# A change to a kernel

A Trainium2 kernel in raw Bass. Each change is traced through the code before it is run; then its result is given, and at the end why.

## The inputs

From the reference program:

~~~python
kernel_name = 'mk_macaron_d4_jaxref_r8_1ab274'
~~~

The reference program's inputs, by name, type and shape:

~~~text
L0_attn_x: float32 [1, 2048, 128]
L0_attn_w_qkv: float32 [128, 384]
L0_attn_w_out: float32 [128, 128]
L0_attn_pos_bias: float32 [44, 16]
L0_attn_scale_embed: float32 [44, 8]
L0_attn_if_gain: float32 [16]
L0_ffn_w_gate: float32 [352, 128]
L0_ffn_w_up: float32 [352, 128]
L0_ffn_w_down: float32 [128, 352]
L1_attn_wq: float32 [128, 128]
L1_attn_bq: float32 [128]
L1_attn_wk: float32 [128, 128]
L1_attn_bk: float32 [128]
L1_attn_wv: float32 [128, 128]
L1_attn_bv: float32 [128]
L1_attn_wo: float32 [128, 128]
L1_attn_bo: float32 [128]
L1_ffn_wqkv: float32 [2, 128, 1536]
L1_ffn_q_scale: float32 [2, 64]
L1_ffn_k_scale: float32 [2, 64]
L1_ffn_wo: float32 [2, 512, 128]
L1_ffn_ln_g: float32 [2, 128]
L1_ffn_ln_b: float32 [2, 128]
L1_ffn_w1: float32 [2, 128, 682]
L1_ffn_b1: float32 [2, 682]
L1_ffn_w2: float32 [2, 341, 128]
L1_ffn_b2: float32 [2, 128]
L2_attn_Wq: float32 [128, 128]
L2_attn_bq: float32 [128]
L2_attn_Wk: float32 [128, 128]
L2_attn_bk: float32 [128]
L2_attn_Wv: float32 [128, 128]
L2_attn_bv: float32 [128]
L2_attn_Wo: float32 [128, 128]
L2_attn_bo: float32 [128]
L2_ffn_w_router: float32 [8, 128]
L2_ffn_w1: float32 [128, 2048]
L2_ffn_w2: float32 [2048, 128]
L3_attn_Wq: float32 [128, 128]
L3_attn_bq: float32 [128]
L3_attn_Wk: float32 [128, 128]
L3_attn_bk: float32 [128]
L3_attn_Wv: float32 [128, 128]
L3_attn_bv: float32 [128]
L3_attn_Wp: float32 [128, 128]
L3_attn_bp: float32 [128]
L3_attn_rel_bias_table: float32 [32, 16]
L3_ffn_Wr: float32 [128, 8]
L3_ffn_br: float32 [8]
L3_ffn_W1: float32 [8, 128, 512]
L3_ffn_b1: float32 [8, 512]
L3_ffn_W2: float32 [8, 512, 128]
L3_ffn_b2: float32 [8, 128]
~~~

## The kernel

This version passes the check below. Parts that the changes do not touch are left out, as marked.

~~~python
from contextlib import ExitStack
import numpy as np
import concourse.bass as bass
from concourse import mybir
ALU = mybir.AluOpType
ACT = mybir.ActivationFunctionType
AXX = mybir.AxisListType.X
F32 = mybir.dt.float32
BF16 = mybir.dt.bfloat16
I32 = mybir.dt.int32
N = 2048
NT = 16
# ... lines 13 to 15 left out
NEG = -1.0e30
# ... lines 17 to 19 left out
def const_arrays():
# ... lines 21 to 41 left out
    first = np.where(k < 0, f(NEG), band).astype(f)
    c["c_band"] = np.concatenate([band, first], axis=1)
    half = np.arange(0, 64, 2, dtype=f)
    inv = (f(1) / np.power(f(10000), half / f(64))).astype(f)
    fr = np.arange(N, dtype=f)[:, None] * inv[None, :]
    base = (half + f(0.4 * 64)) / f(1.4 * 64)
# ... lines 48 to 62 left out
    copy = np.arange(128) // 8 % 4
    c["c_rep"] = np.stack([copy == 0, -1.0 * (copy >= 2), -1.0 * (copy % 2 == 1), copy > 0], 1).astype(f)
# ... lines 65 to 67 left out
    hot = np.zeros((32, 2, 384), f)
    neg = np.zeros((16, 2, 384), f)
    for y in range(383):
        for v, dl in ((0, 255 - y), (1, y - 127)):
            if dl >= 0:
                hot[bucket[dl], v, y] += 1
                hot[31, v, y] -= 1
            else:
                neg[:, v, y] = NEG
    c["c_hot"] = hot.reshape(32, 768)
    c["c_neg"] = neg.reshape(16, 768)
    return c
class Queue:
    def __init__(self, sem):
        self.sem, self.count, self.items, self.waited = sem, 0, [], {}
    def wait(self, *tokens):
        for t in tokens:
            if not t:
                continue
            if isinstance(t, list):
                self.wait(*t)
            elif self.waited.get(t[0].num, 0) < t[1]:
                self.waited[t[0].num] = t[1]
                self.items.append(lambda e, t=t: e.wait_ge(t[0], t[1]))
    def do(self, fn, *tokens):
        self.wait(*tokens)
        self.count += 1
        self.items.append(lambda e: fn(e).then_inc(self.sem, 1))
        return (self.sem, self.count)
    def now(self):
        return (self.sem, self.count) if self.count else None
    def tt(self, o, a, b, op, *w):
        return self.do(lambda e: e.tensor_tensor(o, a, b, op), *w)
# ... lines 101 to 104 left out
    def stt(self, o, a, s, b, op0, op1, *w):
        return self.do(lambda e: e.scalar_tensor_tensor(o, a, s, b, op0, op1), *w)
    def red(self, o, a, op, *w, neg=None, mag=None):
        return self.do(lambda e: e.tensor_reduce(o, a, AXX, op, negate=neg, apply_absolute_value=mag), *w)
    def copy(self, o, a, *w):
        return self.do(lambda e: e.tensor_copy(o, a), *w)
    def act(self, o, a, f, *w, bias=0.0, scale=1.0, acc=None):
        return self.do(lambda e: e.activation(o, a, f, bias=bias, scale=scale, accum_out=acc), *w)
    def fill(self, o, v, *w):
        return self.do(lambda e: e.memset(o, v), *w)
    def recip(self, o, a, *w):
        return self.do(lambda e: e.reciprocal(o, a), *w)
    def mm(self, parts, *w):
        def fn(e):
            for o, l, r, a, z in parts:
                last = e.matmul(o, l, r, start=a, stop=z, skip_group_check=True)
            return last
        return self.do(fn, *w)
# ... lines 123 to 129 left out
class DmaSem:
    def __init__(self, sem):
        self.sem, self.count = sem, 0
    def load(self, q, o, a, *w):
        q.wait(*w)
        self.count += 16
        q.items.append(lambda e: e.dma_start(o, a).then_inc(self.sem, 16))
        return (self.sem, self.count)
class Arena:
    def __init__(self, t, size):
        self.t, self.size, self.at = t, size, 0
    def f32(self, *shape, parts=128):
        n = int(np.prod(shape))
        a = self.t[0:parts, self.at:self.at + n]
        self.at += n + (n & 1)
        assert self.at <= self.size, ("arena", self.at, self.size)
        return shaped(a, shape)
    def bf16(self, *shape, parts=128):
        n = int(np.prod(shape))
        m = (n + 1) // 2
        a = self.t[0:parts, self.at:self.at + m].bitcast(BF16)
        self.at += m + (m & 1)
        assert self.at <= self.size, ("arena", self.at, self.size)
        return shaped(a[:, 0:n], shape)
# ... lines 154 to 159 left out
def bc(a, shape, *at):
    for x in at:
# ... lines 162 to 165 left out
def build(nc, I, out, scr):
    ctx = ExitStack()
    with ctx:
# ... lines 169 to 173 left out
        g.I, g.scr = I, scr
# ... lines 175 to 177 left out
        g.C = sb("C", 128 * 4 + 16 + 128)
        g.identb = ctx.enter_context(nc.sbuf_tensor("identb", [128, 128], BF16))
        g.st = shaped(sb("st", 96)[:, :], (NT, 6))
        g.mv = shaped(sb("mv", 32)[:, :], (NT, 2))
        g.rs = sb("rs", 16)
        g.half = sb("halves", 16)
        g.wr = Arena(sb("WR", 4200), 4200)
        g.ar = Arena(sb("AR", 41500), 41500)
        ps = ctx.enter_context(nc.psum_tensor("ps", [128, 4096], F32))
        g.ps = ps
# ... lines 188 to 193 stand in the diff
        g.d_x, g.d_c, g.d_w, g.d_out, g.d_scr, g.d_w2 = (
            DmaSem(sem(n)) for n in ("d_x", "d_c", "d_w", "d_out", "d_scr", "d_w2"))
        g.d_st = [DmaSem(sem("d_st%d" % i)) for i in range(2)]
        g.d_ms = [DmaSem(sem("d_ms%d" % i)) for i in range(4)]
        g.d_ps = [DmaSem(sem("d_ps%d" % i)) for i in range(4)]
        g.d_h, g.d_r, g.d_b = (DmaSem(sem(n)) for n in ("d_h", "d_r", "d_b"))
        g.t_x = g.d_x.load(S, g.X, I["L0_attn_x"])
        g.t_c = g.d_c.load(S, g.C[:, :], I["c_mats"])
        g.ident, g.anti, g.shift, g.carry = (g.C[:, 128 * i:128 * i + 128] for i in range(4))
        g.blk = g.C[:, 512:528]
        g.blk8 = g.C[:, 528:656]
        g.t_half = V.fill(g.half[:, :], -0.5)
        V.copy(g.identb[:, :], g.ident, g.t_c)
        barrier(g)
        stages = [l0_ffn, l0_attn, l0_ffn, l1_ffn, l1_attn, l1_ffn,
                  l2_ffn, l2_attn, l2_ffn, l3_ffn, l3_attn, l3_ffn]
        for stage in stages:
            g.ar.at = 0
            stage(g)
            barrier(g)
        t = g.d_out.load(S, out, g.X, g.V.now(), g.A.now(), g.G.now())
        S.wait(t, *[(d.sem, d.count) for d in [g.d_scr] + g.d_ps])
        block = ctx.enter_context(nc.Block())
        @block.vector
        def _(e):
# ... lines 219 to 221 left out
        def _(e):
# ... lines 223 to 225 left out
        def _(e):
# ... lines 227 to 229 left out
        def _(e):
# ... lines 231 to 233 left out
        def _(e):
            for f in S.items:
                f(e)
        assert max(q.count for q in (V, A, G, P, S)) < 60000
def barrier(g):
    tokens = [q.now() for q in (g.V, g.A, g.G, g.P)]
    for q in (g.V, g.A, g.G, g.P, g.S):
        q.wait(*tokens)
    g.free = [None] * 8
def statistics(g, src, c, *w):
    V, G = g.V, g.G
    ts = [V.do(lambda e, k=k: e.bn_stats(g.st[:, 4 * c + k, :], src[k]), *w) for k in range(4)]
    for k in range(4):
        t = V.do(lambda e, k=k: e.bn_aggr(g.mv[:, 4 * c + k, :], g.st[:, 4 * c + k, :]), ts[k])
    cols = slice(4 * c, 4 * c + 4)
    t = V.ts(g.rs[:, cols], g.mv[:, cols, 1], 1e-5, None, ALU.add, None, t)
    return G.tt(g.rs[:, cols], g.rs[:, cols], g.half[:, cols], ALU.pow, t, g.t_half)
def center(g, src, dst, c, t):
    return [g.V.ts(dst[k], src[k], g.mv[:, 4 * c + k, 0:1], g.rs[:, 4 * c + k:4 * c + k + 1], ALU.subtract, ALU.mult, t)
# ... lines 253 to 255 left out
def normalize(g, src, dst, *w):
# ... lines 257 to 260 left out
    def stat(c):
        return early[c] if c in early else statistics(g, four(src, c), c, *w)
    t = stat(0)
    for c in range(1, 5):
        n = stat(c) if c < 4 else None
        out += center(g, four(src, c - 1), four(dst, c - 1), c - 1, t)
        t = n
    return out
def turn(g, src, dst, ready, scale=None, bias=None, shifted=False, banks=(0, 1)):
    A, V, P = g.A, g.V, g.P
    out = []
    for c in range(4):
        b = banks[c % len(banks)]
        t = P.tr([(g.bank[b][:, 128 * k:128 * k + 128], src[:, 4 * c + k, :]) for k in range(4)],
                 g.ident, g.free[b], ready[4 * c:4 * c + 4])
        cols = slice(512 * c, 512 * c + 512)
        if shifted:
            a = A.act(dst[0:64, cols], g.bank[b][0:64, :], ACT.Copy, t)
            v = V.copy(dst[64:128, 512 * c + 1:512 * c + 513], g.bank[b][64:128, :], t)
            g.free[b] = [a, v]
            out.append([a, v])
        elif scale is not None:
            g.free[b] = A.act(dst[:, cols], g.bank[b], ACT.Identity, t, scale=scale, bias=bias)
            out.append(g.free[b])
        else:
            g.free[b] = A.act(dst[:, cols], g.bank[b], ACT.Copy, t)
            out.append(g.free[b])
    return out
def quant(g, dst, src, ng, m, *w):
    V, G = g.V, g.G
# ... lines 291 to 293 left out
    t = V.red(s, src, ALU.max, *w, mag=True)
    t1 = V.ts(r, s, (1.0 / 6.0) * (1.0 + 2.0 ** -22), 1e-12, ALU.mult, ALU.max, t)
    ts = V.ts(s, s, 1.0 / 6.0, 1e-12, ALU.mult, ALU.max, t)
    t = V.recip(r, r, t1)
    t = V.tt(a, src, bc(r, sh, 2), ALU.mult, t)
    t2 = V.stt(b, a, SPLIT, a, ALU.mult, ALU.subtract, t)
    t3 = g.A.act(c, a, ACT.Abs, t)
    t3 = V.ts(ai, c, 1.0, None, ALU.is_lt, None, t3)
    t2 = V.stt(b, a, SPLIT, b, ALU.mult, ALU.subtract, t2)
# ... lines 303 to 305 left out
def l0_ffn(g):
    V, A, G, P, S = g.V, g.A, g.G, g.P, g.S
    ar = g.ar
    if not g.l0_ready:
        g.l0_ready = True
        g.wr.at = 0
# ... lines 312 to 315 left out
        tz = V.fill(W[:, 0:768], 0.0)
# ... lines 317 to 324 left out
        for k in range(2):
            tp = P.tr([(g.bank[k][:, 128 * m:128 * m + min(128, 352 - 128 * m)], wq[0:min(128, 352 - 128 * m), 3 * k + m, :])
                       for m in range(3)], g.ident, t)
            A.act(g.wgu[:, 352 * k:352 * k + 352], g.bank[k][:, 0:352], ACT.Copy, tp)
        tp = P.tr([(g.bank[2][0:min(128, 352 - 128 * m), 128 * m:128 * m + 128],
                    W[:, 768 + 128 * m:768 + min(352, 128 * m + 128)]) for m in range(3)], g.ident)
        A.act(g.wdt[:, 0:2, :], g.bank[2][:, 0:256].rearrange("p (a b) -> p a b", a=2), ACT.Copy, tp)
        t = A.act(g.wdt[0:96, 2, :], g.bank[2][0:96, 256:384], ACT.Copy, tp)
# ... lines 333 to 336 left out
    m = [(ar.f32(88, 16), ar.f32(88, 16), ar.f32(88, 16), ar.f32(88), ar.f32(88)) for _ in range(1)]
    tn = normalize(g, g.X, g.XN, g.t_x)
    tx = []
    for c in range(4):
        x4 = g.XN[:, 4 * c:4 * c + 4, :].rearrange("p a (b k) -> p (a b) k", k=16)
        mm = [z[:, 0:32] for z in m[0]]
        t = quant(g, x4, x4, 32, mm, tn[4 * c:4 * c + 4], V.now())
# ... lines 344 to 349 left out
    def up(c):
        for k in range(4):
# ... lines 352 to 354 left out
            tg = P.mm([(g.bank[b][:, 0:352], lt, g.wgu[:, 0:352], True, True)], g.free[b], tT[c])
            tu = P.mm([(g.bank[b + 1][:, 0:352], lt, g.wgu[:, 352:704], True, True)], g.free[b + 1])
# ... lines 357 to 393 left out
def l0_attn(g):
    V, A, G, P, S = g.V, g.A, g.G, g.P, g.S
    ar = g.ar
    I = g.I
# ... lines 398 to 414 left out
    SM = ar.f32(4, NJ, 16)
    mx = ar.f32(4, 16)
    sm = ar.f32(4, 16)
    EP = ar.bf16(4, NJ, 3, 16)
# ... lines 419 to 436 left out
    tn = normalize(g, g.X, g.XN)
# ... lines 438 to 447 left out
    g.free[2] = g.free[3] = [g.free[2], g.free[3]]
# ... lines 449 to 452 left out
    def score_steps(c):
# ... lines 454 to 461 left out
        def gather(j, first, last):
            gr, b = j // 8, j // 8 % 2
# ... lines 464 to 472 left out
        for gr in range(6):
# ... lines 474 to 482 left out
    def soft_steps(c):
# ... lines 484 to 506 left out
        def split(k):
            t = G.tt(SM[:, k, :, :], SM[:, k, :, :], EP[:, k, :, 0, :], ALU.subtract, tkn[k])
            t1 = A.act(EP[:, k, :, 1, :], SM[:, k, :, :], ACT.Copy, t)
# ... lines 510 to 530 left out
    def value_steps(c):
        pair = {}
        def spread(j):
            b = 5 + j % 2
            t = P.mm([(g.bank[b], sel[:, j % 2, :], ET[:, c % 2, j // 2, :], True, True)], tet[c, j // 2],
                     g.free[b], tsel)
            s = j % NPR
            o = PAD + 512 * c - OFFS[j]
            pair[j] = V.tt(PV[s], g.bank[b], VT[:, o:o + 512], ALU.mult, t, pvf[s], tv, tq[:c + 1])
            g.free[b] = pair[j]
            if j == NJ - 1:
                etf[c % 2] = t
            if j % 2:
                pair[j] = G.tt(PV[s - 1], PV[s - 1], PV[s], ALU.add, pair[j], pair[j - 1])
                pvf[s] = pair[j]
# ... lines 546 to 571 left out
def weave(*lists):
    order = sorted((a + (b - a) * (i + 0.5) / len(x), k, i) for k, (x, a, b) in enumerate(lists) for i in range(len(x)))
    for _, k, i in order:
        lists[k][0][i]()
def l1_ffn(g):
    V, A, G, P, S = g.V, g.A, g.G, g.P, g.S
    ar = g.ar
    I = g.I
    tn = normalize(g, g.X, g.XN)
# ... lines 581 to 587 left out
    for l in range(2):
        ar.at = mark
        g.wr.at = 0
# ... lines 591 to 595 left out
        LG = g.wr.f32(2)
# ... lines 597 to 612 left out
        QK = ar.f32(3, 1024)
# ... lines 614 to 621 left out
        PB = ar.f32(3, 8, 192)
# ... lines 623 to 627 left out
        GS = ar.f32(2, 512)
# ... lines 629 to 662 left out
        def rotate(i):
# ... lines 664 to 666 left out
            for j in range(2):
                b, t, sq = tpr[i, j]
                src = g.bank[b].rearrange("p (h d) -> p h d", h=8)
# ... lines 670 to 679 left out
            t1 = G.tt(QK[:, q2, :], QK[:, q2, :], T2, ALU.add, ta)
# ... lines 681 to 694 left out
        def turn_k(i):
# ... lines 696 to 699 left out
            g.free[b] = tkt[i] = A.act(KTA[:, :, 64 + 128 * i:192 + 128 * i],
                                       g.bank[b].rearrange("p (a b) -> p a b", a=4), ACT.Copy, t)
        def place():
            return {h: g.bank[2 * (h % 2) + h // 4][:, 192 * (h // 2 % 2):192 * (h // 2 % 2) + 192] for h in range(8)}
        def scores(i):
# ... lines 705 to 708 left out
            for h in range(8):
                p = 64 * (h % 2)
                parts.append((where[h], QT[p:p + 64, i % 2, h // 2, :],
                              KTA[p:p + 64, h // 2, 128 * i:128 * i + 192], False, True))
            t = P.mm(parts, tqt[i], tkt[i], tkt.get(i - 1), last["s"], tband)
# ... lines 714 to 716 left out
            for o in range(2):
                t = V.red(nv[:, o], v[:, 2 * o:2 * o + 2], ALU.max, t, nbfree[i % 2], neg=True)
            t = V.tt(nb[:, i % 2, :], nb[:, i % 2, :], rn[:, i % 4, 0:8], ALU.mult, t, trn[i])
            tnb[i] = t
        def exps(i, heads):
            where = place()
            for h in heads:
                te[i] = A.act(PB[:, i % 3, h, :], where[h], ACT.Exp,
                              tnb[i], pbfree[i % 3], scale=rn[:, i % 4, h:h + 1], bias=nb[:, i % 2, h:h + 1],
# ... lines 726 to 733 left out
        def divide(i):
            t = V.recip(rs[:, i % 3, :], rs[:, i % 3, :], te[i])
            tp[i] = V.tt(PB[:, i % 3, :, :], PB[:, i % 3, :, :], bc(rs[:, i % 3, :], [128, 8, 192], 2), ALU.mult, t)
        def turn_weights(i, k):
            b = bank()
            t = P.tr([(g.bank[b][:, 128 * h:128 * h + 128], PB[:, i % 3, 4 * k + h, 64:192]) for h in range(4)],
                     g.ident, g.free[b], tp[i])
            g.free[b] = A.act(PT[:, 4 * k:4 * k + 4, :].rearrange("p a b -> p (a b)"), g.bank[b],
                              ACT.Copy, t, ptfree[0])
            tpt.setdefault(i, []).append(g.free[b])
            b = bank()
            t = P.tr([(g.bank[b][0:64, 128 * h:128 * h + 128], PB[:, i % 3, 4 * k + h, 0:64]) for h in range(4)],
                     g.ident, g.free[b])
            g.free[b] = V.copy(PTP[:, 4 * k:4 * k + 4, :].rearrange("p a b -> p (a b)"),
                               g.bank[b][0:64, :], t, ptfree[0])
            tpt[i].append(g.free[b])
# ... lines 750 to 754 left out
        def values(i):
# ... lines 756 to 758 left out
            for n in range(16):
                h = n // 4 * 2 + n % 2
                o = g.bank[b][64 * (h % 2):64 * (h % 2) + 64, 128 * (h // 2):128 * (h // 2) + 128]
                if n % 4 < 2:
                    parts.append((o, VS[:, i % 7, 64 * h:64 * h + 64], PT[:, h, :], True, False))
                else:
                    parts.append((o, VP[:, vp, 64 * h:64 * h + 64], PTP[:, h, :], False, True))
            t = P.mm(parts, g.free[b], tpt[i], tv[i], tv.get(i - 1), tz)
            ptfree[0] = vfree[i % 7] = vpfree[vp] = t
            g.free[b] = tot[i] = A.act(OT[:, i % 2, :, :].rearrange("p a b -> p (a b)"), g.bank[b], ACT.Copy, t,
                                       otfree[i % 2])
        def outward(i):
            b = bank()
            t = P.mm([(g.bank[b][:, 0:128], OT[:, i % 2, k, :], WO[:, k, :], k == 0, k == 3) for k in range(4)],
# ... lines 773 to 775 left out
        def shift(c):
            own = XF[:, 4 * c:4 * c + 4, :]
            to = [txo[i] for i in range(4 * c, 4 * c + 4)]
            txc[c] = G.copy(XC[:, c, :], XF[:, 4 * c + 3, 64:128], to)
            t1 = G.copy(H2[:, c % 2, :, 0:64], own[:, :, 0:64], to, h2free[c % 2])
# ... lines 781 to 784 left out
            if c:
                parts.append((o[:, 0, :], g.carry, XC[:, c - 1, :], False, True))
            tm = P.mm(parts, to, g.free[b], txc.get(c - 1))
            g.free[b] = t = A.act(H2[:, c % 2, :, 64:128], o, ACT.Copy, tm, h2free[c % 2])
            tb2[c] = G.tt(own, own, bc(B2, [128, 4, 128], 1), ALU.add, tm, txc[c], t1, tw)
            four = [H2[:, c % 2, k, :] for k in range(4)]
            th2[c] = center(g, four, four, c, statistics(g, four, c, t, t1))
        def turn_h(c):
# ... lines 793 to 796 left out
            g.free[b] = txt[c] = A.act(g.XT[:, 512 * c:512 * c + 512], g.bank[b], ACT.Identity, t, scale=LG[:, 0:1],
                                       bias=LG[:, 1:2])
        def up(c):
            tht[c] = []
            rh = g.XT[:, 512 * c:512 * c + 512]
            for m in range(3):
                r, n = min(128, 341 - 128 * m), (3 * c + m) % 2
                b1, b0 = bank(), bank()
                t1 = P.mm([(g.bank[b1][0:r, :], W1[:, 341 + 128 * m:341 + 128 * m + r], rh, True, True)], txt[c],
                          g.free[b1])
                t0 = P.mm([(g.bank[b0][0:r, :], W1[:, 128 * m:128 * m + r], rh, True, True)], g.free[b0])
                t1 = A.act(GS[0:r, n, :], g.bank[b1][0:r, :], ACT.Gelu, t1, gsfree[n], bias=B1[0:r, 3 + m:4 + m])
                g.free[b1] = t1
                t = V.stt(HT[0:r, c % 2, m, :], g.bank[b0][0:r, :], B1[0:r, m:m + 1], GS[0:r, n, :],
                          ALU.add, ALU.mult, t0, t1, htfree[c % 2])
                g.free[b0] = gsfree[n] = t
                tht[c].append(t)
        def down(c):
# ... lines 815 to 818 left out
            for k in range(4):
                for m in range(3):
                    r = min(128, 341 - 128 * m)
                    parts.append((g.bank[b][:, 128 * k:128 * k + 128], HT[0:r, c % 2, m, 128 * k:128 * k + 128],
                                  W2[0:r, m, :], m == 0, m == 2))
            htfree[c % 2] = t = P.mm(parts, tht[c], g.free[b])
            xs = XF[:, 4 * c:4 * c + 4, :].rearrange("p a b -> p (a b)")
            g.free[b] = t = V.tt(xs, g.bank[b], xs, ALU.add, t, tb2[c])
            if l == 1:
                txn[c] = V.stt(g.X[:, 4 * c:4 * c + 4, :], XF[:, 4 * c:4 * c + 4, :], 0.5,
# ... lines 829 to 831 left out
        order = ((proj_q, 0), (proj_k, 0), (rotate, 0), (scores, 3), (proj_v, 0), (divide, 4), (turn_k, 2),
# ... lines 833 to 835 left out
        for i in range(NT + 10):
            if i + 1 < NT:
                scale_rotation(i + 1)
            for step, lag in order:
# ... lines 840 to 846 left out
def attn8(g, pre, names, scale, causal):
    V, A, G, P, S = g.V, g.A, g.G, g.P, g.S
    ar = g.ar
    I = g.I
    W = ar.f32(6 if causal else 4, 128)
    bqk = ar.f32(4 if causal else 2)
    bvb = ar.f32(2, 128)
    MK = ar.f32(4)
# ... lines 855 to 857 left out
    g.d_w.load(S, MK, I["c_rep"])
    tw = g.d_w.load(S, bvb, I[pre + "bvo"])
    slots = 2 if causal else 4
    RC = ar.f32(2, 2048)
    REP = ar.f32(4, 128)
    QK = ar.f32(2, slots, 2048)
    MQK = ar.bf16(2, slots, 2048)
    HI = ar.bf16(4, 512)
    VV = ar.f32(NT, 16, 9)
    AO = g.XN
    MX = ar.f32(2, 4, 4, 4)
    MN = ar.f32(2, 4, 128)
    OT = ar.f32(2, 512)
# ... lines 871 to 926 stand in the diff
        cols = slice(512 * c, 512 * c + 512)
        t = P.mm([(g.bank[b], W[:, k, :], g.XT[:, cols], True, True)], g.free[b], tT[c], tw)
        if not causal:
            g.free[b] = trc[c, k] = A.act(RC[:, k, cols], g.bank[b], ACT.Identity, t, bias=bqk[:, k:k + 1])
            return
        t2 = P.mm([(g.bank[b + 1], W[:, 4 + k, :], g.XT[:, cols], True, True)], g.free[b + 1])
        g.free[b] = t = V.stt(RC[:, k, cols], g.bank[b], bqk[:, k:k + 1], ROT[:, 0, cols], ALU.add, ALU.mult, t, trot)
        g.free[b + 1] = t2 = V.stt(F2[:, k, :], g.bank[b + 1], bqk[:, 2 + k:3 + k], ROT[:, 1, cols], ALU.add, ALU.mult,
                                   t2, f2f[k])
        trc[c, k] = f2f[k] = G.tt(RC[:, k, cols], RC[:, k, cols], F2[:, k, :], ALU.add, t, t2)
    tsp = {}
    hif = [None] * 4
    nhi = [0]
    skf = [None] * slots
    def spread(gr, c, k, b):
        s, x = gr % slots, nhi[0] % 4
        nhi[0] += 1
        cols = slice(512 * c, 512 * c + 512)
        t = P.mm([(g.bank[b], REP[:, gr, :], RC[:, k, cols], True, True)], g.free[b], trc[c, k], trep)
        if k:
            A.act(QK[:, 1, s, cols], g.bank[b], ACT.Identity, t, tw, skf[s], scale=MK[:, 0:1], bias=MK[:, 3:4])
# ... lines 948 to 955 stand in the diff
        t = P.mm([(g.bank[b][:, 0:128], g.XT[:, 128 * i:128 * i + 128], W[:, 2, :], True, True)], g.free[b], tT[i // 4])
        g.free[b] = V.tt(VV[:, i, :, 0:8], g.bank[b][:, 0:128].rearrange("p (h d) -> p h d", h=16),
                         bvb[:, 0, :].rearrange("p (h d) -> p h d", h=16), ALU.add, t, tw, tov)
        tvv.append(g.free[b])
    O = 4
    stages = [(gr, qc) for gr in range(4) for qc in range(4)]
    last_kt = [4 * qc + 3 if causal else NT - 1 for gr, qc in stages]
    mxf, mnf, otf = ([None] * 2 for _ in range(3))
    pbf = [None] * 4
    tm, te, tot, tmx = {}, {}, {}, {}
    ring = [0]
    def spare():
        b = 5 + ring[0] % 3
        ring[0] += 1
        return b
    def keys_of(n, st):
# ... lines 972 to 977 stand in the diff
        w = min(512, keys_of(n, st) - 512 * kc)
        lo, hi = max(128 * (i - 1), 512 * kc), min(128 * (i + 1), 512 * kc + w)
        near = causal and hi > lo
        out = []
        for h in (2 * half, 2 * half + 1):
            b = spare()
            t = P.mm([(g.bank[b][:, 0:w], MQK[32 * h:32 * h + 32, 0, s, 128 * i:128 * i + 128],
                       MQK[32 * h:32 * h + 32, 1, s, 512 * kc:512 * kc + w], True, not near)],
                     g.free[b], tsp[gr, qc, 0], [tsp[gr, c, 1] for c in range((512 * kc + w + 511) // 512)])
            bias = (g.bank[b][:, lo - 512 * kc:hi - 512 * kc], antib,
                    HBB[:, 3, 4 * gr + h, lo - 128 * (i - 1):hi - 128 * (i - 1)], False, True) if near else None
            out.append((n, h, st, kc, w, b, bias, t))
        return out
    def max_near(units):
        parts = [u[6] for u in units if u[6]]
        if parts:
            P.mm(parts, thb)
    def max_reduce(units, t=None):
        for n, h, st, kc, w, b, _, own in units:
            g.free[b] = V.red(MX[:, n % 2, h, st, kc:kc + 1], g.bank[b][:, 0:w], ALU.max, t or own, mxf[n % 2])
    def max_close(n):
        q, nk = n % 2, (stages[n][1] + 1 if causal else 4)
        o = MN[:, q, :, 8:128:32].rearrange("p i h -> p h i")
        tmx[n] = mxf[q] = V.red(o, MX[:, q, :, :, 0:nk], ALU.max, V.now(), mnf[q], tmn, neg=True)
    def max_rows(n):
        gr, qc = stages[n]
        q, s, b = n % 2, gr % slots, spare()
        mnf[q] = P.tr([(g.bank[b][:, 128 * i:128 * i + 128], MN[:, q, i, :]) for i in range(4)], g.ident, tmx[n], g.free[b])
        x = QK[:, 0, s, 512 * qc:512 * qc + 512]
        g.free[b] = tm[n] = V.tt(x, x, g.bank[b], ALU.add, mnf[q], tsp[gr, qc, 0])
    def score_pair(n, kt, u):
        gr, qc = stages[n]
        s, lo, b = gr % slots, low(n, kt), 2 * u
        near = []
        a, z = max(128 * kt, 512 * qc), min(128 * kt + 256, 512 * qc + 512)
        parts = []
        for k in range(2):
            h = 2 * u + k
            parts.append((g.bank[b + k][:, lo:512], QK[32 * h:32 * h + 9, 1, s, 128 * kt:128 * kt + 128],
                          QK[32 * h:32 * h + 9, 0, s, 512 * qc + lo:512 * qc + 512], True, not (causal and z > a)))
            if causal and z > a:
                near += [(g.bank[b + k][:, a - 512 * qc:z - 512 * qc], antib,
                          HBB[:, m, 4 * gr + h, a - 128 * kt:z - 128 * kt], False, m == 2) for m in range(3)]
        return P.mm(parts, g.free[b], g.free[b + 1], tm[n], tsp[gr, kt // 4, 1]), near
    def exp_pair(n, kt, u, t):
        b, x, lo = 2 * u, (2 * kt + u) % 4, low(n, kt)
        src = g.ps[:, 512 * b:512 * b + 1024].rearrange("p (a b) -> p a b", a=2)[:, :, lo:512]
        dst = PB[:, x, :].rearrange("p (a b) -> p a b", a=2)[:, :, lo:512]
        te[n, kt, u] = g.free[b] = g.free[b + 1] = A.act(dst, src, ACT.Exp, t, pbf[x], thb, scale=scale)
    def value_step(n, kt):
        gr, lo = stages[n][0], low(n, kt)
        x = 2 * kt % 4
        parts = [(g.bank[O][32 * h:32 * h + 9, lo:512], VV[:, kt, 4 * gr + h, :],
                  PB[:, x + h // 2, 512 * (h % 2) + lo:512 * (h % 2) + 512], kt == 0, kt == last_kt[n])
                 for h in range(4)]
        t = P.mm(parts, te[n, kt, 0], te[n, kt, 1], g.free[O] if kt == 0 else None, tvv, tov)
        pbf[x] = pbf[x + 1] = t
        if kt == last_kt[n]:
            q = n % 2
            if stages[n][1] == 3:
                skf[gr % slots] = t
            g.free[O] = tot[n] = A.act(OT[:, q, :], g.bank[O], ACT.Copy, t, otf[q])
    def finish(n):
        gr, qc = stages[n]
        q, b = n % 2, spare()
# ... lines 1043 to 1047 left out
        g.free[b] = V.tt(AO[:, 4 * qc:4 * qc + 4, 32 * gr:32 * gr + 32].rearrange("p i (h d) -> p i h d", h=4),
                         v[:, :, :, 0:8], bc(RD[:, q, :, :], [128, 4, 4, 8], 3), ALU.mult, t)
    steps = [(n, kt) for n in range(16) for kt in range(last_kt[n] + 1)]
    area = [(512 - low(n, kt)) / 512.0 for n, kt in steps]
    begin, at = {}, 0.0
    for (n, kt), a in zip(steps, area):
        begin.setdefault(n, at)
        at += a
    units = [(n, st, kc) for n in range(16) for st in range(4) for kc in range((keys_of(n, st) + 511) // 512)]
    full, cum = {}, 0.0
    upto = []
    for n, st, kc in units:
        cum += min(512, keys_of(n, st) - 512 * kc) / 512.0
        upto.append(cum)
# ... lines 1062 to 1064 left out
    def target(p):
        need = [(begin[n] - MARGIN, full[n]) for n in range(16)]
        x = full[15]
        for (p0, f0), (p1, f1) in zip(need, need[1:]):
            if p < p1:
                x = f0 + max(0.0, (p - p0) / (p1 - p0)) * (f1 - f0)
                break
        return max(x, min(p + lead, full[0] + 1.5 * p)) + 1e-6
    done = [0, 0]
    rows_due, fin_due = [], []
    def next_pairs(half, limit, most):
        out = []
        while done[half] < len(units) and upto[done[half]] <= limit and len(out) < most:
            n, st, kc = units[done[half]]
            out += [(n, half, st, kc)]
            done[half] += 1
        return out
    def closed():
        k = min(done)
        n = units[k][0] if k < len(units) else 16
# ... lines 1085 to 1140 stand in the diff
            if pk == last_kt[pn]:
# ... lines 1142 to 1149 stand in the diff
        finish(fin_due.pop(0))
    finish(15)
    tao = [V.now()] * NT
    tb = G.tt(g.X, g.X, bc(bvb[:, 1, :], [128, NT, 128], 1), ALU.add, tw, tn)
    tT = turn(g, AO, g.XT, tao)
    for c in range(4):
        b = 2 + c % 2
        t = P.mm([(g.bank[b][:, 128 * k:128 * k + 128], g.XT[:, 512 * c + 128 * k:512 * c + 128 * k + 128], W[:, 3, :],
                   True, True) for k in range(4)], tT[c], g.free[b])
        xs = g.X[:, 4 * c:4 * c + 4, :].rearrange("p a b -> p (a b)")
        g.free[b] = V.tt(xs, g.bank[b], xs, ALU.add, t, tb)
# ... lines 1161 to 1165 left out
def l2_attn(g):
    V, A, G, P, S = g.V, g.A, g.G, g.P, g.S
    ar = g.ar
    I = g.I
# ... lines 1170 to 1179 left out
    KV = ar.f32(2, 256)
# ... lines 1181 to 1185 left out
    tn = normalize(g, g.X, g.XN)
    tT = turn(g, g.XN, g.XT, tn)
    to = G.fill(VO[:, :, 128:130], 1.0)
    tq = []
    for c in range(4):
        b = 2 + c % 2
        t = P.mm([(g.bank[b], W[:, 0, :], g.XT[:, 512 * c:512 * c + 512], True, True)], tT[c], g.free[b], tw)
        g.free[b] = A.act(QT[:, 512 * c:512 * c + 512], g.bank[b], ACT.Relu, t, bias=bq[:, 0:1])
        tq.append(g.free[b])
    kvf = [None, None]
    tk = []
    for i in range(NT):
        b = 4 + i % 2
        t = P.mm([(g.bank[b][:, 0:256], g.XT[:, 128 * i:128 * i + 128],
                   W[:, 1:3, :].rearrange("p a b -> p (a b)"), True, True)], g.free[b], tT[i // 4])
        t1 = V.tt(KV[:, i % 2, 0:128], g.bank[b][:, 0:128], bb[:, 0, :], ALU.add, t, kvf[i % 2])
        t2 = V.tt(VO[:, i, 0:128], g.bank[b][:, 128:256], bb[:, 1, :], ALU.add)
        g.free[b] = t2
        for k in range(2):
            t = V.ts(KS[:, i, k, :], KV[:, i % 2, 0:128], 0.0, sc[:, i, k:k + 1], ALU.max, ALU.mult, t1)
        kvf[i % 2] = t
        tk += [t, t2]
    for k in range(2):
        t = P.mm([(g.bank[6 + k][:, 0:129], KS[:, i, k, :], VO[:, i, 0:129], i == 0, i == NT - 1) for i in range(NT)],
# ... lines 1210 to 1214 left out
    for i in range(NT):
        b = 2 + i % 2
        q = i % 2
        t = P.mm([(g.bank[b][:, 0:288], QT[:, 128 * i:128 * i + 128], R4.rearrange("p a b -> p (a b)"), True, True)],
                 g.free[b], tq, tr4)
        t = V.ts(T1[:, q, :], g.bank[b][:, 0:144], sc[:, i, 0:1], None, ALU.mult, None, t, tf[q])
        t = V.stt(T3[:, q, :], g.bank[b][:, 144:288], sc[:, i, 1:2], T1[:, q, :], ALU.mult, ALU.add, t)
        g.free[b] = t
# ... lines 1223 to 1225 left out
                 bc(T3[:, q, 128:144], [128, 16, 8], 2), ALU.mult, t, tT)
        tf[q] = t
        tao.append(t)
    tb = G.tt(g.X, g.X, bc(bb[:, 2, :], [128, NT, 128], 1), ALU.add, tn, tw)
    g.P.wait(tk)
    tT = turn(g, g.XN, g.XT, tao)
    for c in range(4):
        b = 4 + c % 2
        t = P.mm([(g.bank[b][:, 128 * k:128 * k + 128], g.XT[:, 512 * c + 128 * k:512 * c + 128 * k + 128], W[:, 3, :],
                   True, True) for k in range(4)], tT[c], g.free[b])
# ... lines 1236 to 1241 stand in the diff
    I = g.I
    pre = "L2f_" if top2 else "L3f_"
    W1 = ar.f32(8, nf * 128)
    W2 = ar.f32(8, nf, 128)
    WR = ar.f32(8)
    BR = ar.f32(8)
    LT = ar.f32(2, 8, 8)
    g.d_w.load(S, WR, I[pre + "wr"])
    g.d_w.load(S, BR, I[pre + "br"]) if not top2 else None
    tw = g.d_w.load(S, LT, I["c_lt"])
    if not top2:
        B1 = ar.f32(8, nf)
        B2 = ar.f32(128, parts=8)
# ... lines 1255 to 1260 stand in the diff
    HT = ar.f32(nf, 2048)
    L = ar.f32(NT, 8)
    L2 = ar.f32(NT, 8)
    m = ar.f32(NT)
    BE = ar.f32(NT, 64)
    TM = ar.f32(NT, 64)
    tn = normalize(g, g.X, g.XN)
    tT = turn(g, g.XN, g.XT, tn)
    t = P.mm([(g.bank[2][:, 8 * i:8 * i + 8], g.XT[:, 128 * i:128 * i + 128], WR, True, True) for i in range(NT)],
             tT, tw, g.free[2])
    lg = g.bank[2][:, 0:128].rearrange("p (i e) -> p i e", e=8)
    if top2:
        t = V.copy(L, lg, t)
    else:
        t = V.tt(L, lg, bc(BR, [128, NT, 8], 1), ALU.add, t, tw)
    g.free[2] = t
    s8, s88 = [128, NT, 8], [128, NT, 8, 8]
    t = V.red(m, L, ALU.max, t)
    t = V.tt(L, L, bc(m, s8, 2), ALU.subtract, t)
# ... lines 1280 to 1293 left out
    if top2:
        t = V.stt(L2, L2, 1.5, L, ALU.is_lt, ALU.mult, tr)
        t = V.red(m, L2, ALU.add, t)
        t = V.recip(m, m, t)
        t = V.ts(m, m, 0.5, None, ALU.mult, None, t)
        tg = V.tt(L2, L2, bc(m, s8, 2), ALU.mult, t)
    else:
        t = V.tt(BE, BE, bc(LT[:, 1, :, :].rearrange("p a b -> p (a b)"), [128, NT, 64], 1), ALU.add, tr)
        for i in range(NT):
            t2 = V.tt(tm[:, i], be[:, i], pj[:, i], ALU.mult, t)
        t2 = V.red(BE[:, :, 0:8], TM.rearrange("p i (e j) -> p i e j", e=8), ALU.add, t2, t)
        t3 = V.ts(BE[:, :, 8:16], L2, 0.5, None, ALU.is_lt, None, t)
        t = V.ts(BE[:, :, 0:8], BE[:, :, 0:8], 0.8, None, ALU.is_lt, None, t2)
# ... lines 1307 to 1312 stand in the diff
    for e in range(8):
        for c in range(4):
            th = []
            for m1 in range(nf):
                b = n % 4
                n += 1
                t = P.mm([(g.bank[b], W1[:, e, 128 * m1:128 * m1 + 128], g.XT[:, 512 * c:512 * c + 512], True, True)],
                         g.free[b], tw2)
                o = HT[:, m1, 512 * c:512 * c + 512]
                if top2:
                    t = A.act(o, g.bank[b], ACT.Gelu, t, hf.get((m1, c)))
                elif m1 % 2 or e == 0:
                    t = A.act(o, g.bank[b], ACT.Relu, t, hf.get((m1, c)), bias=B1[:, e, m1:m1 + 1])
# ... lines 1326 to 1328 left out
                th.append(t)
# ... lines 1330 to 1334 left out
    if not top2:
        for c in range(4):
# ... lines 1337 to 1339 left out
            g.free[b] = A.act(GT[:, 512 * c:512 * c + 512], g.bank[b][0:8, :], ACT.Copy, t)
            t = g.free[b]
            b = 6 + c % 2
            t = P.mm([(g.bank[b][:, 128 * k:128 * k + 128], GT[:, 512 * c + 128 * k:512 * c + 128 * k + 128], B2,
# ... lines 1344 to 1347 left out
def moe_down(g, what, HT, W2, L2, nf, hf, tg, txs):
# ... lines 1349 to 1351 left out
    for k in range(4):
        for m1 in range(nf):
            parts.append((g.bank[b][:, 128 * k:128 * k + 128], HT[:, m1, 512 * c + 128 * k:512 * c + 128 * k + 128],
                          W2[:, e, m1, :], m1 == 0, m1 == nf - 1))
    t = g.P.mm(parts, th, g.free[b])
    for m1 in range(nf):
        hf[(m1, c)] = t
    for k in range(4):
        i = 4 * c + k
        txs[i] = g.V.stt(g.X[:, i, :], g.bank[b][:, 128 * k:128 * k + 128], L2[:, i, e:e + 1], g.X[:, i, :],
                         ALU.mult, ALU.add, t, tg, txs[i])
    g.free[b] = txs[4 * c + 3]
# ... lines 1364 to 1369 left out
def lay_out(x):
# ... lines 1371 to 1374 left out
    for k in ("L0_attn_w_qkv", "L0_attn_w_out", "L0_ffn_w_gate", "L0_ffn_w_up", "L0_ffn_w_down",
              "L1_ffn_wqkv", "L1_ffn_wo", "L1_ffn_w1", "L1_ffn_w2", "L3_attn_rel_bias_table"):
# ... lines 1377 to 1393 left out
    for pre, src, names, tr in (("L1a_", "L1_attn_", ("wq", "wk", "wv", "wo"), True),
                                ("L3a_", "L3_attn_", ("Wq", "Wk", "Wv", "Wp"), False),
                                ("L2a_", "L2_attn_", ("Wq", "Wk", "Wv", "Wo"), True)):
        for d, n in zip(("wq", "wk", "wv", "wo"), names):
            w = a[src + n]
            o[pre + d] = np.ascontiguousarray(w.T) if tr else w
            if src == "L3_attn_" and d in ("wq", "wk"):
                o[pre + d + "r"] = np.ascontiguousarray(w[:, half8])
        bo = a[src + ("bp" if src == "L3_attn_" else "bo")]
        if pre == "L2a_":
            o[pre + "bq"] = np.ascontiguousarray(np.stack([a[src + "bq"], a[src + "bq"]], 1))
            o[pre + "bb"] = rep(np.stack([a[src + "bk"], a[src + "bv"], bo], 0))
        else:
            b4 = [a[src + "bq"], a[src + "bk"]]
            if src == "L3_attn_":
                b4 += [v[half8] for v in b4]
            o[pre + "bqk"] = np.ascontiguousarray(np.stack(b4, 1))
            o[pre + "bvo"] = rep(np.stack([a[src + "bv"], bo], 0))
# ... lines 1412 to 1422 left out
def program(nc, arrays):
    named, I = {}, {}
    for name, v in arrays.items():
        named["in_" + name] = v
        I[name] = nc.dram_tensor("in_" + name, v.shape, mybir.dt.from_np(v.dtype), kind="ExternalInput").ap()
    out = nc.dram_tensor("out_0", (128, NT, 128), F32, kind="ExternalOutput").ap()
    scr = {"parts": nc.dram_tensor("scr_parts", (2, 3, 128, 2048), BF16, kind="Internal").ap(),
           "bias": nc.dram_tensor("scr_bias", (16, 768), F32, kind="Internal").ap()}
    build(nc, I, out, scr)
# ... lines 1432 to 1440 left out
~~~

## The check

Each version is built for the chip and then run in the instruction-level simulator with its race detector on. The run must end, and the outputs must be finite and agree with the reference within bounds. A version can fail by a data race, a semaphore race, a deadlock, NaN or inf, wrong values, a read of memory that it has not written, or a refusal by the build. The simulator fills memory that was never written with NaN and refuses most reads of bytes that still belong to an earlier tile. The race detector takes semaphore waits and drains, with what follows from them, as order. Queue order serves between TensorE's matmuls and transposes, except in the row-tile case below; on another engine it does not order a compute instruction's write after an earlier compute instruction's read, whatever the distance. It also counts as data races, when nothing orders them, two engines on one PSUM bank and 32-partition quadrant, reads included; two matmuls from different row tiles of one tiling mode into one bank and quadrant; and two Pool instructions in which different Q7 cores both read or both write the same 16 partitions, the cores being counted from each operand's start partition. A wait on an engine's compute instruction covers its earlier compute instructions. Most reads of SBUF or PSUM bytes last written under another tensor's name are refused, padding included.

## Change 1, to the kernel above

~~~diff
--- before.py
+++ after.py
@@ -188,6 +188,7 @@
         g.bank = [ps[:, 512 * b:512 * b + 512] for b in range(8)]
         g.free = [None] * 8
         g.early = {}
+        g.near_bias = None
         V, A, G, P, S = (Queue(sem(n)) for n in ("s_dve", "s_act", "s_pool", "s_pe", "s_sp"))
         g.V, g.A, g.G, g.P, g.S = V, A, G, P, S
         g.l0_ready = False
@@ -871,56 +872,24 @@
     RD = ar.f32(2, 4, 4)
     thb = None
     if causal:
-        HBB = ar.bf16(4, 16, 256)
+        HBB, thb = g.near_bias
         antib = ar.bf16(128)
         V.copy(antib, g.anti)
         F2 = ar.f32(2, 512)
-        HB = ar.f32(16, 256)
+        f2f = [None, None]
         g.wr.at = 0
         ROT = g.wr.f32(2, 2048)
         trot = g.d_r.load(S, ROT, I["c_rot8"])
-    PB = HB.rearrange("p a b -> p (a b)").rearrange("p (a b) -> p a b", a=4) if causal else ar.f32(4, 1024)
+    PB = ar.f32(4, 1024)
+    assert not causal or ar.at <= 41500 - 8192
     tmn = G.fill(MN.rearrange("p a b c -> p (a b c)"), 0.0)
     trep = None
     for gr in range(4):
         one = g.ident[:, 32 * gr:32 * gr + 32].rearrange("p (h d) -> p h d", h=4)
         trep = G.copy(REP[:, gr, :].rearrange("p (h n d) -> p h n d", h=4, n=4), bc(one, [128, 4, 4, 8], 2))
-    tov = G.fill(VV[:, :, :, 8:9], 1.0) if not causal else None
+    tov = G.fill(VV[:, :, :, 8:9], 1.0)
     tn = normalize(g, g.X, g.XN)
     tT = turn(g, g.XN, g.XT, tn)
-    if causal:
-        xn = VV.rearrange("p a b c -> p (a b c)")
-        hot, neg, tab = xn[0:32, 0:768], xn[0:16, 768:1536], xn[0:32, 1536:1552]
-        g.d_b.load(S, hot, I["c_hot"])
-        g.d_b.load(S, neg, I["c_neg"])
-        t = g.d_b.load(S, tab, I["L3_attn_rel_bias_table"])
-        t0 = P.mm([(g.bank[6][0:16, 0:384], tab, hot[:, 0:384], True, True)], t, g.free[6])
-        t1 = P.mm([(g.bank[7][0:16, 0:384], tab, hot[:, 384:768], True, True)], g.free[7])
-        t0 = V.tt(neg[:, 0:384], neg[:, 0:384], g.bank[6][0:16, 0:384], ALU.add, t0)
-        t1 = V.tt(neg[:, 384:768], neg[:, 384:768], g.bank[7][0:16, 0:384], ALU.add, t1)
-        g.free[6], g.free[7] = t0, t1
-        t = g.d_scr.load(S, g.scr["bias"], neg, t0, t1)
-        S.wait(t)
-        tov = G.fill(VV[:, :, :, 8:9], 1.0, t)
-        src = g.scr["bias"]
-        def load_bias(v, t):
-            for h in range(16):
-                ap = bass.AP(src.tensor, src.offset + h * 768 + v * 384, [[1, 128], [1, 256]])
-                tl = g.d_h.load(S, HB[:, h, :], ap, t)
-            return tl
-        tl = load_bias(0, None)
-        f2f = [None, None]
-    def bias_part(n):
-        nonlocal thb, tl
-        if n == 0:
-            thb = A.act(HBB[:, 3, :, :], HB, ACT.Copy, tl)
-            tl = load_bias(1, thb)
-        elif n == 1:
-            tl = A.act(HBB[:, 0, :, :], HB, ACT.Copy, tl)
-            tl = V.tt(HB, HB, HBB[:, 0, :, :], ALU.subtract, tl)
-        else:
-            tl = A.act(HBB[:, 1, :, :], HB, ACT.Copy, tl)
-            thb = V.tt(HBB[:, 2, :, :], HB, HBB[:, 1, :, :], ALU.subtract, tl)
     trc = {}
     def compact(c, k):
         b = 2 * k
@@ -948,8 +917,11 @@
         else:
             A.act(QK[:, 0, s, cols], g.bank[b], ACT.Copy, t, tw, skf[s], scale=MK[:, 0:1])
         t = A.act(HI[:, x, :], g.bank[b], ACT.Copy, hif[x])
-        g.free[b] = hif[x] = tsp[gr, c, k] = V.stt(MQK[:, k, s, cols], HI[:, x, :], MK[:, 1 + k:2 + k], g.bank[b],
-                                                   ALU.mult, ALU.add, t)
+        return gr, c, k, b, x, t
+    def spread_low(gr, c, k, b, x, t):
+        s = gr % slots
+        g.free[b] = hif[x] = tsp[gr, c, k] = V.stt(MQK[:, k, s, 512 * c:512 * c + 512], HI[:, x, :], MK[:, 1 + k:2 + k],
+                                                   g.bank[b], ALU.mult, ALU.add, t)
     tvv = []
     def project_v(i):
         b = 5 + i % 3
@@ -972,6 +944,10 @@
         return 128 * (4 * stages[n][1] + st + 1) if causal else N
     def low(n, kt):
         return max(0, 128 * (kt - 4 * stages[n][1])) if causal else 0
+    def is_near(n, half, st, kc):
+        i = 4 * stages[n][1] + st
+        w = min(512, keys_of(n, st) - 512 * kc)
+        return causal and min(128 * (i + 1), 512 * kc + w) > max(128 * (i - 1), 512 * kc)
     def max_pair(n, half, st, kc):
         gr, qc = stages[n]
         s, i = gr % slots, 4 * qc + st
@@ -1085,56 +1061,77 @@
         while len(tmx) < n:
             rows_due.append(len(tmx))
             max_close(len(tmx))
-    extra = []
+    def step_products(n, kt, goal):
+        pairs = [next_pairs(half, goal, 3) for half in (1, 0)]
+        order = [p[i] for i in range(3) for p in pairs if i < len(p)]
+        first = max_pair(*order[0]) if order else []
+        t0, near0 = score_pair(n, kt, 0)
+        t1, near1 = score_pair(n, kt, 1)
+        rest = order[1:]
+        late = any(u[6] for u in first)
+        if not late:
+            max_reduce(first)
+            while rest and not is_near(*rest[0]):
+                max_reduce(max_pair(*rest.pop(0)))
+        else:
+            max_near(first)
+            tn = P.now()
+        if near0:
+            t0 = P.mm(near0, thb)
+            t1 = P.mm(near1, thb)
+        if late:
+            max_reduce(first, tn)
+        exp_pair(n, kt, 0, t0)
+        exp_pair(n, kt, 1, t1)
+        for x in rest:
+            pair = max_pair(*x)
+            max_near(pair)
+            max_reduce(pair, P.now())
+    extra, half_done = [], []
     V.fill(g.bank[O], 0.0, g.free[O])
     g.free[O] = V.now()
-    for c in range(4):
-        for k in range(2):
-            compact(c, k)
-        if causal and c < 3:
-            bias_part(c)
+    for c in range(5):
         if c >= 1:
-            spread(0, c - 1, 0, 1 if not causal else 5)
-            spread(0, c - 1, 1, 3 if not causal else 6)
-    spread(0, 3, 0, 1 if not causal else 5)
-    spread(0, 3, 1, 3 if not causal else 6)
+            for k in range(2):
+                half_done.append(spread(0, c - 1, k, 5 + k))
+        if c < 4:
+            for k in range(2):
+                compact(c, k)
+        while half_done:
+            spread_low(*half_done.pop(0))
     for i in range(NT):
         project_v(i)
     todo = [(gr, c, k) for gr in range(1, slots) for c in range(4) for k in (1, 0)]
     ne = 0
     goal = target(0.0)
-    while upto[done[1]] <= goal:
+    while todo or half_done or upto[done[1]] <= goal:
+        was, half_done = half_done, []
+        for _ in range(2 if len(todo) > 8 else 1):
+            if todo:
+                half_done.append(spread(*todo.pop(0), ne % 4))
+                ne += 1
         for half in (0, 1):
             for x in next_pairs(half, goal, 1):
                 u = max_pair(*x)
                 max_near(u)
                 max_reduce(u, P.now())
-        closed()
+        for x in was:
+            spread_low(*x)
         if rows_due:
             max_rows(rows_due.pop(0))
-        if todo:
-            spread(*todo.pop(0), ne % 4)
-            ne += 1
-    while todo:
-        spread(*todo.pop(0), ne % 4)
-        ne += 1
+        closed()
+    while rows_due:
+        max_rows(rows_due.pop(0))
     p = 0.0
     for j, (n, kt) in enumerate(steps):
-        goal = target(p + area[j])
-        for u in range(2):
-            t, near = score_pair(n, kt, u)
-            for x in next_pairs(1 - u, goal, 3):
-                pair = max_pair(*x)
-                max_near(pair)
-                max_reduce(pair, P.now() if causal else None)
-            if near:
-                P.mm(near, thb)
-            exp_pair(n, kt, u, P.now() if causal else t)
+        step_products(n, kt, target(p + area[j]))
         if rows_due:
             max_rows(rows_due.pop(0))
         closed()
         if fin_due:
             finish(fin_due.pop(0))
+        elif extra:
+            spread_low(*spread(*extra.pop(0), spare()))
         if j >= 1:
             pn, pk = steps[j - 1]
             value_step(pn, pk)
@@ -1142,8 +1139,6 @@
                 fin_due.append(pn)
                 if slots == 2 and stages[pn][1] == 3 and stages[pn][0] + 2 < 4:
                     extra += [(stages[pn][0] + 2, c, k) for c in range(4) for k in (1, 0)]
-        if extra and j % 2:
-            spread(*extra.pop(0), spare())
         p += area[j]
     value_step(*steps[-1])
     if fin_due:
@@ -1236,6 +1231,37 @@
         xs = g.X[:, 4 * c:4 * c + 4, :].rearrange("p a b -> p (a b)")
         g.free[b] = V.tt(xs, g.bank[b], xs, ALU.add, t, tb)
         settled(g, c, g.free[b])
+def near_bias(g):
+    V, G, P, S = g.V, g.G, g.P, g.S
+    top = Arena(g.ar.t, 41500)
+    top.at = 41500 - 8192 - 4096 - 1552
+    xn = top.f32(1552)
+    HB = top.f32(16, 256)
+    HBB = top.bf16(4, 16, 256)
+    hot, neg, tab = xn[0:32, 0:768], xn[0:16, 768:1536], xn[0:32, 1536:1552]
+    g.d_b.load(S, hot, g.I["c_hot"])
+    g.d_b.load(S, neg, g.I["c_neg"])
+    t = g.d_b.load(S, tab, g.I["L3_attn_rel_bias_table"])
+    def rest():
+        t0 = P.mm([(g.bank[6][0:16, 0:384], tab, hot[:, 0:384], True, True)], t, g.free[6])
+        t1 = P.mm([(g.bank[7][0:16, 0:384], tab, hot[:, 384:768], True, True)], g.free[7])
+        t0 = V.tt(neg[:, 0:384], neg[:, 0:384], g.bank[6][0:16, 0:384], ALU.add, t0)
+        t1 = V.tt(neg[:, 384:768], neg[:, 384:768], g.bank[7][0:16, 0:384], ALU.add, t1)
+        g.free[6], g.free[7] = t0, t1
+        tn = g.d_scr.load(S, g.scr["bias"], neg, t0, t1)
+        S.wait(tn)
+        src = g.scr["bias"]
+        def load_bias(v, t):
+            for h in range(16):
+                ap = bass.AP(src.tensor, src.offset + h * 768 + v * 384, [[1, 128], [1, 256]])
+                tl = g.d_h.load(S, HB[:, h, :], ap, t)
+            return tl
+        tl = G.copy(HBB[:, 3, :, :], HB, load_bias(0, None))
+        tl = G.copy(HBB[:, 0, :, :], HB, load_bias(1, tl))
+        tl = G.tt(HB, HB, HBB[:, 0, :, :], ALU.subtract, tl)
+        tl = G.copy(HBB[:, 1, :, :], HB, tl)
+        g.near_bias = HBB, G.tt(HBB[:, 2, :, :], HB, HBB[:, 1, :, :], ALU.subtract, tl)
+    return rest
 def moe(g, nf, top2):
     V, A, G, P, S = g.V, g.A, g.G, g.P, g.S
     ar = g.ar
@@ -1255,6 +1281,7 @@
         GT = ar.f32(2048, parts=8)
         g.d_w.load(S, B1, I[pre + "b1"])
         tw = g.d_w.load(S, B2, I[pre + "b2"])
+        bias_steps = [] if g.near_bias else near_bias(g)
     for e in range(8):
         g.d_w2.load(S, W1[:, e, :], I[pre + "w1"][:, e, :])
         tw2 = g.d_w2.load(S, W2[:, e, :, :], I[pre + "w2"][:, e, :, :])
@@ -1307,6 +1334,8 @@
         t = V.tt(BE[:, :, 0:8], BE[:, :, 0:8], BE[:, :, 8:16], ALU.max, t, t3)
         t = V.tt(L2, BE[:, :, 0:8], L, ALU.mult, t)
         tg = V.ts(L2, L2, 0.5, None, ALU.mult, None, t)
+    if not top2 and bias_steps:
+        bias_steps()
     hf = {}
     n = 0
     txs = [None] * NT
~~~

### Trace

1. The hunks, in diff order.
- `build`: adds `g.near_bias = None`.
- `attn8` setup: the causal branch takes `HBB, thb = g.near_bias`. `HBB` and `HB` leave the stage's own arena, `PB` becomes its own `ar.f32(4, 1024)`, an assert is added, `tov` is filled at once, and the bias block is removed.
- `spread` is split. The P matmul and two A reads of bank `b` stay; `spread_low` does the V read and sets `g.free[b]`, `hif[x]`, `tsp`.
- `is_near` is added.
- Driver: `step_products`, a new prologue on banks 5 and 6, a new filling loop on banks 0 to 3, and `extra` moved.
- `near_bias(g)`: top of AR, banks 6 and 7, semaphores `d_b`, `d_scr`, `d_h`, Pool copies and subtracts.
- `moe`: calls `near_bias` and later `bias_steps()`.

2. Top of AR, in fp32 words. `top.at` = 41500 − 8192 − 4096 − 1552 = 27660. `xn` takes 27660 to 29212 and `HB` takes 29212 to 33308. `HBB` holds 16384 bf16 values, or 8192 words, and ends at 41500, so `self.at <= self.size` holds with equality.

3. Causal `attn8` use: W 768, bqk 4, bvb 256, MK 4, RC 4096, REP 512, QK 8192, MQK 4096, HI 1024, VV 2304, MX 128, MN 1024, OT 1024, RD 32, antib 64, F2 1024, PB 4096. The sum is 28648 against the asserted 33308. HBB therefore survives l3_attn. The non-causal total is 39590, with PB as before.

4. Can `moe`'s own buffers reach 27660? W1, W2 and HT take 4096·nf words. WR, BR, LT, B1, B2, GT, L, L2, m, BE and TM add about 4640 + 8·nf. At nf = 4 that is about 21060, and at nf = 5 about 25160; only nf ≥ 6 collides. The value of nf stands in a left-out line. No printed line shows a collision, but this remains a residual risk.

5. Who sets `g.near_bias` before its read? The stage order is `..., l2_ffn, l3_ffn, l3_attn, l3_ffn`. The first l3_ffn has `top2` false and the attribute None, so `near_bias(g)` returns `rest`, which is called after the gate and sets the pair. The second l3_ffn gets `[]` and skips it. l1_attn is non-causal and does not read the pair.

6. Bias chain. Three `d_b` loads add 48, and P waits for the count after the third. `t0` and `t1` go to banks 6 and 7 behind `g.free[6]` and `g.free[7]`; V adds after each. S stores `neg` after both V tokens and waits for `d_scr`, as the Trainium skill's DMA page requires of a DMA reading what another wrote. Sixteen `d_h` loads reach 256, and Pool waits for that total. The second sixteen wait on Pool's first copy, so overwriting HB is ordered, and they reach 512. Every later Pool operation waits on the previous token, which the skill's GPSIMD page asks for across cores. All span 128 partitions.

7. Is any operand illegal there? Pool touches only SBUF. PSUM is read by V, one PSUM input per instruction. A Pool subtract mixing fp32 and bf16 already occurs in `G.tt(SM..., EP..., ALU.subtract, ...)`. The Hankel read ends at 127 + 255 = 382, inside 384. The removed A and V versions computed the same pieces.

8. Could S or Pool block? S waits for V, V for P, and P for loads issued earlier on S, ahead of the weight loads. The second batch waits on Pool's first copy, which waits only on the first batch. No edge points to later work. The barrier then includes `G.now()`, so HBB is complete before l3_attn.

9. `thb` used to be a late V token and thereby covered `V.copy(antib, g.anti)`. It is now an earlier-stage Pool token. Is P's read of antib unordered? The first `max_near` follows a `max_pair`, whose matmul waits on `tsp[gr, qc, 0]`, a V token issued after the antib copy. A wait on it covers the copy.

10. VV: `tov` now fills column 8 at once, and nothing else uses VV as scratch. `project_v` and `value_step` both wait on `tov`.

11. Does anything take a bank between `spread` and `spread_low`, while `g.free[b]` is old? Prologue c = 0: compact uses banks 0 to 3. c = 1: spreads of chunk 0 use 5 and 6, compact(1) uses 0 to 3, then the lows close both. c = 4: spreads and lows only. `project_v` comes after on 5 to 7 and sees the new tokens. `trc[c-1, k]` exists by then.

12. Filling loop. The first trip spreads on banks 0 and 1 with `was` empty. The second spreads on 2 and 3, then lows 0 and 1. The third returns to 0 and 1, whose tokens are set. HI slots follow the same cycle of four, so `hif[x]` comes from the use four earlier. With `len(todo) <= 8` one spread per trip is only slacker. Non-causal has 24 items, causal 8. The loop ends only when `todo` and `half_done` are empty, so every `tsp` of the resident slots exists. MAX pairs use 5 to 7 and are reduced at once.

13. Does a filling-loop `max_pair` read a `tsp` not yet set? `goal = target(0.0)` is constant. In the causal case stage 1 begins at 2.5 and stage 2 at 9; gr 1 begins at n = 4. MARGIN is in left-out lines, but the old code consumed the same goal before its remaining spreads. All gr 0 keys are set in the prologue.

14. Row order: `max_rows` now precedes `closed()`, one trip later. A stage has at least four units per half and one is taken per trip, so `max_rows(0)` precedes `max_close(2)`. The drain loop fixes `tm` before step 0.

15. `step_products`: `first` holds two spare banks. In either branch it is reduced before another `max_pair`. Score pairs take 0,1 and 2,3 behind the previous exponentials' `g.free`. If near, `t0` and `t1` become the tokens of the bias matmuls, both ahead of the exps. `near0` and `near1` are empty together, since a and z depend only on n and kt. Units left in `rest` get `max_near` and then `P.now()`. The inner `tn` is local, so the outer `tn` for `tb` is intact.

16. `rest` popping uses `is_near`, whose lo and hi match `max_pair`'s. A near unit is thus never reduced before its bias.

17. `extra`: one spread per step without a finish, against every second step before, so gr 2 is ready sooner. `spread_low(*spread(...))` leaves no gap. `skf[s]` is a P token already issued in `value_step`, so A cannot wait on a later matmul. V's MQK write follows A's HI write, which follows that wait.

18. Weighing: no fault is found. The riskiest new access is the read of HBB in l3_attn, written a stage earlier at the top of AR. The barrier with `G.now()` closes its order, and the 28648 total against 33308 closes its space. Unseen nf is what could upset this, through an overlap in moe. A pass is forecast.

Verdict before the run: it passes the check (chance of passing: 83 in 100).

### Result

The version passed the check. It also gave the right result on a Trainium2 chip.

## Why change 1 passed

A near version failed with a data race:

~~~text
PsumBankConflict: PSUM bank conflict (core 0): Activation READ(ps) and the earlier PE WRITE(ps) both use PSUM bank 6, partitions 0-31, and nothing orders them: the earlier instruction is PE instruction #11424 and engine Activation is only synchronized with PE instructions through #11413.
Prior Instruction I-32771 :  PE Matmult out=[dt.float32@ps_set+3072:[[4096, 128], [1, 512]]] in=[dt.bfloat16@AR_set+33808:[[83000, 32], [1, 512]], dt.bfloat16@AR_set+31248:[[83000, 32], [1, 128]]] start_tensor_calc=True stop_tensor_calc=True tile_size=(32, 128) tile_position=(0, 0)  update:S[s_pe]++1
[cut]
~~~

From that version to this one:

~~~diff
--- before.py
+++ after.py
@@ -1126,7 +1126,4 @@
     for j, (n, kt) in enumerate(steps):
         step_products(n, kt, target(p + area[j]))
-        for x in half_done:
-            spread_low(*x)
-        half_done = []
         if rows_due:
             max_rows(rows_due.pop(0))
@@ -1135,5 +1132,5 @@
             finish(fin_due.pop(0))
         elif extra:
-            half_done.append(spread(*extra.pop(0), spare()))
+            spread_low(*spread(*extra.pop(0), spare()))
         if j >= 1:
             pn, pk = steps[j - 1]
@@ -1295,6 +1292,4 @@
     BE = ar.f32(NT, 64)
     TM = ar.f32(NT, 64)
-    if not top2 and bias_steps:
-        bias_steps()
     tn = normalize(g, g.X, g.XN)
     tT = turn(g, g.XN, g.XT, tn)
@@ -1340,4 +1335,6 @@
         t = V.tt(L2, BE[:, :, 0:8], L, ALU.mult, t)
         tg = V.ts(L2, L2, 0.5, None, ALU.mult, None, t)
+    if not top2 and bias_steps:
+        bias_steps()
     hf = {}
     n = 0
~~~

The fragile place is the split of `spread`. It leaves bank `b` with two Activation reads pending and `g.free[b]` still holding an older token until `spread_low` runs.

The near version deferred that call: `half_done.append(spread(*extra.pop(0), spare()))`, with the low part only after the next `step_products`. `spare()` cycles over banks 5, 6 and 7, and each `max_pair` takes two. A second pair therefore comes back to the pending bank and passes on the stale `g.free[b]`.

The message fits. PE #11424 writes `ps+3072`, which is bank 6, from 32 partitions of bf16 in AR; by the printed sizes these are MQK operands, and `max_pair` is the only printed reader of MQK. The Activation read is one of `spread`'s, since no other printed Activation instruction of `attn8` reads banks 5 to 7. It is ordered with PE only through #11413, which fits the spread's own matmul: four matmuls of `value_step`, two of the first pair and four of the score pairs come between. The other hunks of the diff move `bias_steps` in `moe`, which reads no MQK.

Here `spread_low(*spread(*extra.pop(0), spare()))` sets `g.free[b]` to the V token before any later `spare()`. That V instruction waits on the second Activation read, so the next user of the bank waits for all three readers. The prologue and the filling loop also hold spreads open, but set the tokens before those banks are taken again.

The rule comes from the check's text and the skill's PSUM page: two engines on one bank and quadrant must be ordered.

The trace in hindsight. Step 17 decided it: "`spread_low(*spread(...))` leaves no gap", with steps 11 and 12 asking the same question of the prologue and filling loop. Step 18 nevertheless ranked HBB as the riskiest access; the near run shows the open bank was a real one. One imprecise detail in step 6: "Every later Pool operation waits on the previous token". The second `G.copy` waits on the `d_h` token of `load_bias(1, tl)`, and those loads wait on the first copy, so the order holds through the DMA. The sums recount: 28648, 39590, 27660 and 33308. Step 4 rested on the left-out nf and step 13 on the left-out MARGIN; the pass settles that neither broke this version.

To carry over. When a helper that releases a PSUM bank is split in two, count the calls that can hand out that bank between the halves, and check that its free token is set before the ring returns to it.
